# A change to a kernel

A Trainium2 kernel in raw Bass. Each change is traced through the code before it is run; then its result is given, and at the end why.

## The inputs

From the reference program:

~~~python
kernel_name = 'mk_dlrm_tower_d1_rec_r8_702ea5'
~~~

The reference program's inputs, by name, type and shape:

~~~text
r_dense_x: float32 [2048, 128]
ids: int32 [2048, 26]
tbl_0: float32 [1250, 128]
tbl_1: float32 [12500, 128]
tbl_2: float32 [1250, 128]
tbl_3: float32 [125000, 128]
tbl_4: float32 [1250, 128]
tbl_5: float32 [1250, 128]
tbl_6: float32 [1000, 128]
tbl_7: float32 [1000, 128]
tbl_8: float32 [12500, 128]
tbl_9: float32 [1000, 128]
tbl_10: float32 [1000, 128]
tbl_11: float32 [1000, 128]
tbl_12: float32 [1000, 128]
tbl_13: float32 [1250, 128]
tbl_14: float32 [12500, 128]
tbl_15: float32 [1000, 128]
tbl_16: float32 [1000, 128]
tbl_17: float32 [12500, 128]
tbl_18: float32 [12500, 128]
tbl_19: float32 [1000, 128]
tbl_20: float32 [12500, 128]
tbl_21: float32 [1250, 128]
tbl_22: float32 [1000, 128]
tbl_23: float32 [1250, 128]
tbl_24: float32 [1250, 128]
tbl_25: float32 [12500, 128]
W_top1: float32 [479, 512]
b_top1: float32 [512]
W_top2: float32 [512, 256]
b_top2: float32 [256]
W_top3: float32 [256, 1]
~~~

## The kernel

This version passes the check below. Lines that stand in the diff are not repeated here, as marked.

~~~python
from contextlib import ExitStack
import concourse.bass as bass
from concourse import mybir
F32 = mybir.dt.float32
F32R = mybir.dt.float32r
I32 = mybir.dt.int32
I16 = mybir.dt.int16
ALU = mybir.AluOpType
ACT = mybir.ActivationFunctionType
B, D, F = 2048, 128, 26
NF = F + 1
H1, H2 = 512, 256
P = 128
TILE = P
STEP = 2 * TILE
TILES, STEPS = B // TILE, B // STEP
N1, N2 = H1 // P, H2 // P
OH_FIELDS = (6, 7, 9, 10, 11, 12, 15, 16, 19, 22)
OH_ROWS = 1000
NOH = len(OH_FIELDS)
KT = -(-OH_ROWS // P)
KB = 1
UNIT = 2
# ... lines 24 to 37 stand in the diff
GBANKS = GROUPS // BANKG
GCOLS = SM * NF
DQ, DB = 4, 3
LAST_D = DQ * DB + 1
LAST_N = NF // DB
# ... lines 43 to 48 stand in the diff
    return min(P, OH_ROWS - P * k)
def tower_kernel(nc, x, ids_g, ids_oh, gathered, oh_tables, w1_pairs, w1_dense, w2, w3, b1, b2, out):
    ctx = ExitStack()
    with ctx:
        sb = lambda name, shape, dt=F32: ctx.enter_context(nc.sbuf_tensor(name, shape, dt))
        ps = lambda name, shape: ctx.enter_context(nc.psum_tensor(name, shape, F32))
        sem = lambda name: ctx.enter_context(nc.semaphore(name))
        ident = sb("ident", [P, P])
        row_i = sb("row_i", [P, KT], I32)
        row_of = sb("row_of", [P, KT])
        tab = sb("tab", [P, NOH, 2, KT, D], F32R)
        w1_sb = sb("w1_sb", [P, DB + 1, H1])
        w2_sb = sb("w2_sb", [P, N1, H2])
        w3_sb = sb("w3_sb", [P, N2])
# ... lines 63 to 87 stand in the diff
        chunk_l = sem("chunk_l")
        gram_zeroed = sem("gram_zeroed")
        onehot_made = sem("onehot_made")
        onehot_used = sem("onehot_used")
        unit_kept = sem("unit_kept")
        quad_turned = sem("quad_turned")
        quad_kept = sem("quad_kept")
        gram_done = sem("gram_done")
        gram_kept = [sem(f"gram_kept{h}") for h in range(2)]
        turn_out = [sem(f"turn_out{u}") for u in range(2)]
# ... lines 98 to 104 stand in the diff
        w3_done = sem("w3_done")
        y_made = sem("y_made")
# ... lines 107 to 113 stand in the diff
        for n in range(NOH):
            for ks in (range(0, KT // 2), range(KT // 2, KT)):
                chunks.append((n, ks))
        NCHUNKS = len(chunks)
        LOADS = [sum(1 for k in ks if chunk_rows(k) < P) + 1 for n, ks in chunks]
        def stage_of(c):
            return stage[:, 512 * (c % NSTAGE):512 * (c % NSTAGE + 1)]
        def chunk_count(c):
            return 16 * sum(LOADS[b] for b in range(c + 1) if b % NSTAGE == c % NSTAGE)
        def chunk_parts(c):
            n, ks = chunks[c]
            at = stage_of(c)
            full = [k for k in ks if chunk_rows(k) == P]
            at = at.rearrange("p (k d) -> p k d", d=D)
            a, b = full[0], full[-1] + 1
            pieces = [(oh_tables[n][P * a:P * b, :].rearrange("(k p) d -> p k d", p=P), at[:, 0:b - a, :],
                       tab[:, n, 0, a:b, :], tab[:, n, 1, a:b, :])]
            for k in ks:
                r = chunk_rows(k)
                if r < P:
                    pieces.append((oh_tables[n][P * k:P * k + r, :], at[0:r, k - a, :],
                                   tab[0:r, n, 0, k, :], tab[0:r, n, 1, k, :]))
            return pieces
        def unit_at(t, o):
            return t * UNITS + o
        def fill_at(t, o, h):
            return (t * UNITS + o) * FILLS + h
        def quad_at(tile, k):
            return tile * NQ + k
        def by_vector(e, a, b, c0, c1):
# ... lines 144 to 168 stand in the diff
            return ps_g[h % 2][0:P, 0:BANKG * GCOLS].rearrange("p (g c) -> p c g", c=GCOLS)
        @block.gpsimd
        def _(pool):
            nc.gpsimd.memset(ident[:], 0.0).then_inc(consts_made, 1)
            nc.gpsimd.iota(row_i[:], pattern=[[P, KT]], base=0, channel_multiplier=1).then_inc(consts_made, 1)
            pool.wait_ge(consts_made, 2)
            nc.gpsimd.affine_select(out=ident[:], in_=ident[:], compare_op=ALU.not_equal, fill=1.0, base=0,
                                    pattern=[[-1, P]], channel_multiplier=1).then_inc(consts_made, 1)
            def gather(tile):
                u = tile % 2
                if tile < 2:
                    pool.wait_ge(idx_in[tile], 16)
                for k, slots in enumerate(QUADS):
# ... lines 182 to 207 stand in the diff
                for src, at, _, _ in chunk_parts(c):
                    sp.dma_start(at, src).then_inc(chunk_in[c % NSTAGE], 16)
            def load_weights():
                sp.dma_start(w1_sb[0:KZ, 0:DB, :], w1_pairs).then_inc(weights_in, 16)
                sp.dma_start(w1_sb[:, DB, :], w1_dense).then_inc(weights_in, 16)
                sp.dma_start(w2_sb[:], w2).then_inc(weights_in, 16)
            def spread(tile):
                u = tile % 2
                for h in range(2):
                    sp.wait_ge(gram_kept[h], GBANKS // 2 * (tile + 1))
                if tile >= 2:
                    sp.wait_ge(z_in[u], Z_DMAS * 16 * (tile // 2))
                for s in range(S4 // 2 if tile == TILES - 1 else S4):
                    for src, to in strip_out(u, s):
                        sp.dma_start(to, src).then_inc(turn_out[u], 16)
# ... lines 223 to 236 stand in the diff
            sp.dma_start(idx[:, 1:, :], ids_g[:, 1:, :]).then_inc(idx_in[1], 16)
# ... lines 238 to 259 stand in the diff
                    load_ids(t + 2, 2)
# ... lines 261 to 267 stand in the diff
                if t + 1 < STEPS:
                    store_y(t - 1)
# ... lines 270 to 277 stand in the diff
                act.wait_ge(chunk_in[c % NSTAGE], chunk_count(c))
                for _, at, hi, _ in chunk_parts(c):
                    last = nc.scalar.copy(hi, at)
                last.then_inc(chunk_h, 1)
            def keep_unit(t, o):
                n = unit_at(t, o)
                act.wait_ge(onehot_used, fill_at(t, o, FILLS - 1) + 1)
                a = NV + UNIT * o
                nc.scalar.copy(by_vector(t % 2, a, a + UNIT, 0, STEP), ps_o[n % 2][:].rearrange("p f b -> p b f")).then_inc(unit_kept, 1)
            def keep_quad(tile, k):
                m = quad_at(tile, k)
                a, b = QUADS[k][0], QUADS[k][-1] + 1
                cols = TILE * (tile % 2)
                act.wait_ge(quad_turned, m + 1)
                nc.scalar.copy(by_vector(tile // 2 % 2, a, b, cols, cols + TILE), ps_t[m % 2][:, 0:b - a, :].rearrange("p f b -> p b f")
                               ).then_inc(quad_kept, 1)
            def keep_gram(tile):
                if tile:
                    act.wait_ge(turn_out[(tile - 1) % 2], TURN_DMAS * 16 * ((tile + 1) // 2))
                for h in range(1, GBANKS, 2):
                    act.wait_ge(gram_done, GBANKS * tile + h + 1)
                    nc.scalar.copy(gram_of(h), products_of(h)).then_inc(gram_kept[h % 2], 1)
            def layer1(t, bank):
                act.wait_ge(w1_done, 2 * t + bank + 1)
                for i in range(2):
# ... lines 303 to 311 stand in the diff
                    act.wait_ge(w3_done, t)
# ... lines 313 to 361 stand in the diff
                keep_unit(t + 1, 1)
# ... lines 363 to 369 stand in the diff
                layer1(t - 1, 1)
                keep_quad(b, 1)
# ... lines 372 to 395 stand in the diff
            act.wait_ge(z_in[1], Z_DMAS * 16 * (STEPS - 1))
# ... lines 397 to 410 stand in the diff
                dve.wait_ge(chunk_h, c + 1)
                for _, at, hi, lo in chunk_parts(c):
                    last = nc.vector.tensor_tensor(lo, at, f32(hi), ALU.subtract)
                last.then_inc(chunk_l, 1)
            def make(t, o, h):
                n = fill_at(t, o, h)
                if h == 0:
# ... lines 418 to 429 stand in the diff
                        make(t, n // FILLS, n % FILLS)
            def keep_gram(tile):
                if tile:
                    dve.wait_ge(turn_out[(tile - 1) % 2], TURN_DMAS * 16 * ((tile + 1) // 2))
                for h in range(0, GBANKS, 2):
                    dve.wait_ge(gram_done, GBANKS * tile + h + 1)
                    nc.vector.tensor_copy(gram_of(h), products_of(h)).then_inc(gram_kept[h % 2], 1)
# ... lines 437 to 457 stand in the diff
            makes(2, 0, BUFS)
            keep_gram(1)
            for t in range(1, STEPS - 1):
                a, b = 2 * t, 2 * t + 1
                makes(t + 1, BUFS, 3 * FILLS + BUFS)
                keep_gram(a)
                makes(t + 1, 3 * FILLS + BUFS, ALL)
                makes(t + 2, 0, BUFS)
                keep_y(t - 1)
                keep_gram(b)
            t, a, b = STEPS - 1, TILES - 2, TILES - 1
# ... lines 469 to 475 stand in the diff
                n = unit_at(t, o)
                if n >= 2:
                    pe.wait_ge(unit_kept, n - 1)
                if t == 0:
                    pe.wait_ge(chunk_l, 2 * UNIT * (o + 1))
                for h in range(FILLS):
                    m = fill_at(t, o, h)
                    pe.wait_ge(onehot_made, m + 1)
                    for i in range(KB):
                        k = KB * h + i
                        r = chunk_rows(k)
                        for j in range(UNIT):
# ... lines 488 to 511 stand in the diff
                    for g in range(BANKG):
                        b = cols + S4 * (BANKG * h + g)
                        for q in range(S4 // SM):
                            v = emb[t % 2][:, b + SM * q:b + SM * (q + 1), :].rearrange("p b f -> p (b f)")
                            last = nc.tensor.matmul(ps_g[h % 2][HALF_P * q:HALF_P * q + GCOLS, GCOLS * g:GCOLS * (g + 1)],
                                                    v, v, start=True, stop=True)
# ... lines 518 to 530 stand in the diff
                        pe.wait_ge(weights_in, 48)
                elif t:
# ... lines 533 to 602 stand in the diff
                unit(t + 1, 0)
                quad(a, 1)
                unit(t + 1, 1)
# ... lines 606 to 612 stand in the diff
                layer1(t - 1, 1)
                quad(b, 1)
# ... lines 615 to 642 stand in the diff
    from concourse.bass_utils import run_bass_kernel_spmd
    arrays = {name: np.ascontiguousarray(a) for name, a in inputs.items()}
# ... lines 645 to 652 stand in the diff
    a, b = np.triu_indices(NF, k=1)
    row[a, b] = row[b, a] = np.arange(pairs)
    vec = np.array(SLOT_OF)
    laid = np.zeros((KZ, DB, H1), w1.dtype)
    for blk in range(DB):
        for q in range(DQ):
            i = np.arange(NF)
            laid[q * NF + i, blk] = w1[row[vec[i], vec[(i + DB * q + blk + 1) % NF]]]
        i = LAST_N * blk + np.arange(LAST_N)
        laid[DQ * NF:, blk] = w1[row[vec[i], vec[(i + LAST_D) % NF]]]
    arrays["w1_pairs"] = laid
    arrays["w1_dense"] = np.ascontiguousarray(w1[pairs:])
    arrays["w2"] = np.ascontiguousarray(arrays.pop("W_top2").reshape(N1, P, H2).transpose(1, 0, 2))
    arrays["w3"] = np.ascontiguousarray(arrays.pop("W_top3").reshape(N2, P).T)
    arrays["b1"] = np.ascontiguousarray(arrays.pop("b_top1").reshape(N1, P).T)
    arrays["b2"] = np.ascontiguousarray(arrays.pop("b_top2").reshape(N2, P).T)
    nc = bacc.Bacc("TRN2", target_bir_lowering=False, num_devices=1, dynamic_dma_scratch_size=8192)
# ... lines 670 to 676 stand in the diff
~~~

## The check

Each version is built for the chip and then run in the instruction-level simulator with its race detector on. The run must end, and the outputs must be finite and agree with the reference within bounds. A version can fail by a data race, a semaphore race, a deadlock, NaN or inf, wrong values, a read of memory that it has not written, or a refusal by the build. The simulator fills memory that was never written with NaN and refuses most reads of bytes that still belong to an earlier tile.

## Change 1, to the kernel above

~~~diff
--- before.py
+++ after.py
@@ -24,14 +24,17 @@
 UNITS = NOH // UNIT
 FILLS = KT // KB
 BUFS = 12
+RUNS, RUN, PITCH = 3, 171, 172
+FILL = RUNS * RUN
+assert UNIT * STEP <= FILL and RUN < PITCH
 GATHERED = tuple(f for f in range(F) if f not in OH_FIELDS)
 NG = len(GATHERED)
 NV = NG + 1
 SLOT_OF = (F,) + GATHERED + OH_FIELDS
 QF = 4
-QUADS = [range(a, min(NV, a + QF)) for a in range(0, NV, QF)]
+QUADS = [range(a, a + QF) for a in range(1, NV, QF)]
 NQ = len(QUADS)
-assert NOH % UNIT == 0 and KT % KB == 0
+assert NOH % UNIT == 0 and KT % KB == 0 and NG % QF == 0
 S4, SM, HALF_P = 4, 2, 64
 GROUPS = TILE // S4
 BANKG = 8
@@ -43,6 +46,7 @@
 KZ = DQ * NF + LAST_N
 ROW_J = NF + LAST_D
 Z_DMAS = DQ + DB
+WRAP = NF - LAST_D
 TURN_DMAS = 2 * S4
 assert NF * (NF - 1) // 2 == NF * LAST_D and LAST_N * DB == NF and KZ <= P
 def chunk_rows(k):
@@ -63,25 +67,28 @@
         b1_sb = sb("b1_sb", [P, N1])
         b2_sb = sb("b2_sb", [P, N2])
         idx = sb("idx", [P, TILES, NG], I32)
-        rows = [sb(f"rows{u}", [P, NV, D]) for u in range(2)]
-        ids_b = sb("ids_b", [P, NOH, STEP], I16)
-        onehot = [sb(f"onehot{r}", [P, KB, UNIT, STEP], F32R) for r in range(BUFS)]
+        xs = [sb(f"xs{e}", [P, STEP]) for e in range(2)]
+        rows = [sb(f"rows{u}", [P, NG, D]) for u in range(2)]
+        ids_b = sb("ids_b", [P, UNITS, RUNS, PITCH], I16)
+        onehot = [sb(f"onehot{r}", [P, FILL + 1], F32R) for r in range(BUFS)]
         emb = [sb(f"emb{e}", [P, STEP, NF]) for e in range(2)]
         gram = sb("gram", [P, SM, NF, GROUPS])
-        z = sb("z", [P, 2, S4, DB, GROUPS])
+        z = [sb(f"z{e}", [P, 2, S4, DB, GROUPS]) for e in range(2)]
         h1 = sb("h1", [P, N1, STEP])
         h2 = sb("h2", [P, N2, STEP])
-        y_sb = sb("y_sb", [1, STEP])
+        y_sb = sb("y_sb", [HALF_P + 1, TILE])
         turn = [nc.dram_tensor(f"turn{u}", (S4 * NF, ROW_J * GROUPS), F32) for u in range(2)]
         ps_t = [ps(f"ps_t{i}", [P, QF, TILE]) for i in range(2)]
         ps_g = [ps(f"ps_g{i}", [P, 512]) for i in range(2)]
         ps_o = [ps(f"ps_o{i}", [P, UNIT, STEP]) for i in range(2)]
         ps_l = [ps(f"ps_l{i}", [P, 2, STEP]) for i in range(2)]
         consts_made = sem("consts_made")
+        row_made = sem("row_made")
         small_in = sem("small_in")
         idx_in = [sem(f"idx_in{i}") for i in range(2)]
         ids_in = [sem(f"ids_in{o}") for o in range(UNITS)]
         x_in = [sem(f"x_in{u}") for u in range(2)]
+        x_kept = sem("x_kept")
         rows_in = [[sem(f"rows_in{u}_{k}") for k in range(NQ)] for u in range(2)]
         chunk_in = [sem(f"chunk_in{r}") for r in range(13)]
         chunk_h = sem("chunk_h")
@@ -98,7 +105,7 @@
         z_in = [sem(f"z_in{u}") for u in range(2)]
         weights_in = sem("weights_in")
         w1_done = sem("w1_done")
-        w1_last = sem("w1_last")
+        w1_tail = sem("w1_tail")
         h1_made = sem("h1_made")
         w2_done = sem("w2_done")
         h2_made = sem("h2_made")
@@ -107,7 +114,6 @@
         y_out = sem("y_out")
         block = ctx.enter_context(nc.Block())
         f32 = lambda ap: ap.bitcast(F32)
-        x_t = x.rearrange("(t p) d -> t p d", p=TILE)
         stage = emb[1][:].rearrange("p a b -> p (a b)")
         NSTAGE = 13
         chunks = []
@@ -144,25 +150,27 @@
             return emb[e][:, c0:c1, a:b]
         def x_of(t):
             return emb[t % 2][:].rearrange("p (u g s) f -> p u s g f", u=2, s=S4)[:, :, :, :, 0]
-        def by_strip(ap):
-            return ap.rearrange("p (u s g) -> p u s g", s=S4, g=GROUPS)
         def strip_at(s):
             return HALF_P * (s // SM) + NF * (s % SM), s % SM
         def strip_out(u, s):
             p, c = strip_at(s)
             to = turn[u].ap().rearrange("(s i) n -> s i n", s=S4)
             own = gram[p:p + NF, c].rearrange("p j g -> p (j g)")
-            return [(own, to[s, :, 0:NF * GROUPS]), (own[:, 0:LAST_D * GROUPS], to[s, :, NF * GROUPS:])]
-        def z_back(u):
+            wrap = gram[p + WRAP:p + NF, c].rearrange("p j g -> p (j g)")
+            return [(own, to[s, :, 0:NF * GROUPS]), (wrap[:, 0:LAST_D * GROUPS], to[s, WRAP:, NF * GROUPS:])]
+        def z_back(tile):
             row = ROW_J * GROUPS
-            to = z[:, u].rearrange("p s d g -> p s (d g)")
+            u, e = tile % 2, tile // 2 % 2
+            to = z[e][:, u].rearrange("p s d g -> p s (d g)")
             return [(bass.AP(turn[u], (DB * q + 1) * GROUPS, [[row + GROUPS, NF], [NF * row, S4], [1, DB * GROUPS]]),
                      to[NF * q:NF * (q + 1), :, :]) for q in range(DQ)] + [
                     (bass.AP(turn[u], LAST_D * GROUPS + LAST_N * blk * (row + GROUPS),
                              [[row + GROUPS, LAST_N], [NF * row, S4], [1, GROUPS]]),
-                     z[DQ * NF:KZ, u, :, blk, :]) for blk in range(DB)]
-        def last_bank(n):
-            return (ps_o[0], ps_o[1], ps_t[0], ps_t[1])[n][:].rearrange("p a b -> p (a b)")[:, 0:STEP]
+                     z[e][DQ * NF:KZ, u, :, blk, :]) for blk in range(DB)]
+        def tail_chunk(u, n):
+            if u == 0:
+                return ps_o[0][:].rearrange("p a b -> p (a b)")[:, TILE * n:TILE * (n + 1)]
+            return (ps_o[1], ps_t[0])[n // 2][:, n % 2, 0:TILE]
         def gram_of(h):
             return gram[0:P].rearrange("p s j g -> p (s j) g")[:, :, BANKG * h:BANKG * (h + 1)]
         def products_of(h):
@@ -182,26 +190,22 @@
                     if tile >= 2:
                         pool.wait_ge(quad_turned, quad_at(tile - 2, k) + 1)
                     for v in slots:
-                        if SLOT_OF[v] == F:
-                            continue
                         nc.gpsimd.indirect_dma_start(
-                            out=rows[u][:, v, :], out_offset=None, in_=gathered[GATHERED.index(SLOT_OF[v])],
+                            out=rows[u][:, v - 1, :], out_offset=None, in_=gathered[GATHERED.index(SLOT_OF[v])],
                             in_offset=bass.IndirectOffsetOnAxis(ap=idx[:, tile, v - 1:v], axis=0),
                         ).then_inc(rows_in[u][k], 16)
             for tile in range(TILES):
                 gather(tile)
         @block.sync
         def _(sp):
-            def load_x(tile):
-                u = tile % 2
-                if tile >= 2:
-                    sp.wait_ge(quad_turned, quad_at(tile - 2, 0) + 1)
-                sp.dma_start(rows[u][:, 0, :], x_t[tile]).then_inc(x_in[u], 16)
+            def load_x(t):
+                if t >= 2:
+                    sp.wait_ge(w1_done, 2 * (t - 1))
+                sp.dma_start(xs[t % 2][:], x[t]).then_inc(x_in[t % 2], 16)
             def load_ids(t, o):
                 if t:
                     sp.wait_ge(onehot_made, fill_at(t - 1, o, FILLS - 1) + 1)
-                fs = slice(UNIT * o, UNIT * (o + 1))
-                sp.dma_start(ids_b[:, fs, :], ids_oh[t, fs, :].partition_broadcast(P)).then_inc(ids_in[o], 16)
+                sp.dma_start(ids_b[:, o], ids_oh[t, o].partition_broadcast(P)).then_inc(ids_in[o], 16)
             def load_chunk(c):
                 if c >= NSTAGE:
                     sp.wait_ge(chunk_l, c - NSTAGE + 1)
@@ -223,14 +227,20 @@
             def fetch_z(tile):
                 u = tile % 2
                 t = tile // 2
-                if t:
-                    sp.wait_ge(w1_done, 2 * t)
+                if t >= 2:
+                    sp.wait_ge(w1_done, 2 * (t - 1))
                 sp.wait_ge(turn_out[u], TURN_DMAS * 16 * (tile // 2 + 1))
-                for src, to in z_back(u)[:DQ] if tile == TILES - 1 else z_back(u):
+                for src, to in z_back(tile)[:DQ] if tile == TILES - 1 else z_back(tile):
                     sp.dma_start(to, src).then_inc(z_in[u], 16)
             def store_y(t):
                 sp.wait_ge(y_made, t + 1)
-                sp.dma_start(out.rearrange("b o -> o b")[:, STEP * t:STEP * (t + 1)], y_sb[:]).then_inc(y_out, 16)
+                for u in range(2):
+                    sp.dma_start(out.rearrange("b o -> o b")[:, STEP * t + TILE * u:STEP * t + TILE * (u + 1)],
+                                 y_sb[HALF_P * u:HALF_P * u + 1, :]).then_inc(y_out, 16)
+            def store_tail(u):
+                sp.wait_ge(y_made, STEPS + u)
+                a = STEP * (STEPS - 1) + TILE * u
+                sp.dma_start(out.rearrange("b o -> o b")[:, a:a + TILE], y_sb[HALF_P * u:HALF_P * u + 1, :]).then_inc(y_out, 16)
             sp.dma_start(idx[:, 0, :], ids_g[:, 0, :]).then_inc(idx_in[0], 16)
             for c in range(4):
                 load_chunk(c)
@@ -238,22 +248,17 @@
             load_x(0)
             for c in range(4, NCHUNKS):
                 load_chunk(c)
-                if c == 12:
-                    load_x(1)
+            load_x(1)
             load_weights()
-            load_x(2)
             for o in range(UNITS):
                 load_ids(1, o)
             spread(0)
             fetch_z(0)
-            load_x(3)
             for o in range(UNITS):
                 load_ids(2, o)
             for t in range(1, STEPS):
                 spread(2 * t - 1)
                 fetch_z(2 * t - 1)
-                if t + 1 < STEPS:
-                    load_x(2 * t + 2)
                 if t + 2 < STEPS:
                     load_ids(t + 2, 0)
                     load_ids(t + 2, 1)
@@ -261,7 +266,7 @@
                 spread(2 * t)
                 fetch_z(2 * t)
                 if t + 1 < STEPS:
-                    load_x(2 * t + 3)
+                    load_x(t + 1)
                 if t + 2 < STEPS:
                     load_ids(t + 2, 3)
                     load_ids(t + 2, 4)
@@ -270,8 +275,9 @@
             spread(TILES - 1)
             fetch_z(TILES - 1)
             store_y(STEPS - 2)
-            store_y(STEPS - 1)
-            sp.wait_ge(y_out, 16 * STEPS)
+            store_tail(0)
+            store_tail(1)
+            sp.wait_ge(y_out, 32 * STEPS)
         @block.scalar
         def _(act):
             def chunk(c):
@@ -303,9 +309,6 @@
                     n = 2 * bank + i
                     nc.scalar.activation(h1[:, n, :], ps_l[bank][:, i, :], ACT.Relu, bias=b1_sb[:, n:n + 1]
                                          ).then_inc(h1_made, 1)
-            def last_layer1(n):
-                act.wait_ge(w1_last, n + 1)
-                nc.scalar.activation(h1[:, n, :], last_bank(n), ACT.Relu, bias=b1_sb[:, n:n + 1]).then_inc(h1_made, 1)
             def layer2(t):
                 act.wait_ge(w2_done, t + 1)
                 if t:
@@ -313,49 +316,60 @@
                 for n in range(N2):
                     last = nc.scalar.activation(h2[:, n, :], ps_l[0][:, n, :], ACT.Relu, bias=b2_sb[:, n:n + 1])
                 last.then_inc(h2_made, 1)
+            def tail_layer1(u):
+                for half in range(2):
+                    act.wait_ge(w1_tail, 2 * u + (half if u else 1) + 1)
+                    for n in range(2 * half, 2 * half + 2):
+                        nc.scalar.activation(h1[:, n, TILE * u:TILE * (u + 1)], tail_chunk(u, n), ACT.Relu,
+                                             bias=b1_sb[:, n:n + 1]).then_inc(h1_made, 1)
+            def tail_layer2(u):
+                act.wait_ge(w2_done, STEPS + u)
+                act.wait_ge(w3_done, STEPS - 1 + u)
+                for n in range(N2):
+                    last = nc.scalar.activation(h2[:, n, TILE * u:TILE * (u + 1)], ps_l[0][:, n, TILE * u:TILE * (u + 1)],
+                                                ACT.Relu, bias=b2_sb[:, n:n + 1])
+                last.then_inc(h2_made, 1)
+            def keep_x(t):
+                act.wait_ge(x_in[t % 2], 16 * (t // 2 + 1))
+                nc.scalar.copy(x_of(t), xs[t % 2][:].rearrange("p (u s g) -> p u s g", s=S4, g=GROUPS)).then_inc(x_kept, 1)
             for o in range(UNITS):
-                fs = slice(UNIT * o, UNIT * (o + 1))
-                act.dma_start(ids_b[:, fs, :], ids_oh[0, fs, :].partition_broadcast(P)).then_inc(ids_in[o], 16)
+                act.dma_start(ids_b[:, o], ids_oh[0, o].partition_broadcast(P)).then_inc(ids_in[o], 16)
             for dst, src in ((b1_sb, b1), (b2_sb, b2), (w3_sb, w3)):
                 act.dma_start(dst[:], src).then_inc(small_in, 16)
-            act.wait_ge(consts_made, 2)
-            nc.scalar.copy(row_of[:], row_i[:]).then_inc(consts_made, 1)
-            act.wait_ge(small_in, 48)
             def chunks_to(a, b):
                 for c in range(a, b):
                     chunk(c)
-            chunks_to(0, 4)
+            chunks_to(0, 6)
+            keep_x(0)
+            chunks_to(6, 10)
+            keep_unit(0, 0)
             keep_quad(0, 0)
-            chunks_to(4, 6)
-            keep_unit(0, 0)
-            chunks_to(6, 8)
+            chunks_to(10, 14)
+            keep_unit(0, 1)
             keep_quad(0, 1)
-            chunks_to(8, 11)
-            keep_unit(0, 1)
+            chunks_to(14, 17)
             keep_quad(0, 2)
-            chunks_to(11, 15)
             keep_unit(0, 2)
+            chunks_to(17, NCHUNKS)
             keep_quad(0, 3)
-            keep_quad(0, 4)
-            chunks_to(15, 19)
+            keep_unit(0, 3)
             keep_quad(1, 0)
-            keep_unit(0, 3)
-            chunks_to(19, NCHUNKS)
             keep_unit(0, 4)
             keep_gram(0)
             keep_quad(1, 1)
             act.wait_ge(chunk_l, NCHUNKS)
             keep_unit(1, 0)
+            keep_unit(1, 1)
             keep_quad(1, 2)
-            keep_unit(1, 1)
+            keep_unit(1, 2)
             keep_quad(1, 3)
-            keep_unit(1, 2)
-            keep_quad(1, 4)
             keep_unit(1, 3)
             keep_unit(1, 4)
             keep_gram(1)
+            act.wait_ge(small_in, 48)
             for t in range(1, STEPS - 1):
                 a, b = 2 * t, 2 * t + 1
+                keep_x(t)
                 keep_quad(a, 0)
                 keep_unit(t + 1, 0)
                 keep_quad(a, 1)
@@ -363,7 +377,6 @@
                 keep_quad(a, 2)
                 keep_unit(t + 1, 2)
                 keep_quad(a, 3)
-                keep_quad(a, 4)
                 layer1(t - 1, 0)
                 keep_gram(a)
                 keep_quad(b, 0)
@@ -372,24 +385,22 @@
                 keep_unit(t + 1, 3)
                 keep_quad(b, 2)
                 layer2(t - 1)
+                keep_unit(t + 1, 4)
                 keep_quad(b, 3)
-                keep_unit(t + 1, 4)
-                keep_quad(b, 4)
                 keep_gram(b)
             t, a, b = STEPS - 1, TILES - 2, TILES - 1
-            keep_quad(a, 0)
-            keep_quad(a, 1)
-            keep_quad(a, 2)
-            keep_quad(a, 3)
-            keep_quad(a, 4)
+            keep_x(t)
+            for k in range(NQ):
+                keep_quad(a, k)
             keep_gram(a)
+            layer1(t - 1, 0)
+            layer1(t - 1, 1)
             keep_quad(b, 0)
             keep_quad(b, 1)
-            layer1(t - 1, 0)
+            layer2(t - 1)
             keep_quad(b, 2)
-            layer1(t - 1, 1)
+            tail_layer1(0)
             keep_quad(b, 3)
-            keep_quad(b, 4)
             keep_gram(b)
             for h in range(2):
                 act.wait_ge(gram_kept[h], GBANKS // 2 * TILES)
@@ -397,14 +408,13 @@
             for s in range(S4 // 2, S4):
                 for src, to in strip_out(1, s):
                     act.dma_start(to, src).then_inc(turn_out[1], 16)
-            layer2(t - 1)
-            act.wait_ge(w1_done, 2 * t)
+            act.wait_ge(w1_done, 2 * (t - 1))
             act.wait_ge(turn_out[1], TURN_DMAS * 16 * STEPS)
-            for src, to in z_back(1)[DQ:]:
+            for src, to in z_back(TILES - 1)[DQ:]:
                 act.dma_start(to, src).then_inc(z_in[1], 16)
-            for n in range(N1):
-                last_layer1(n)
-            layer2(t)
+            tail_layer2(0)
+            tail_layer1(1)
+            tail_layer2(1)
         @block.vector
         def _(dve):
             def chunk(c):
@@ -418,12 +428,10 @@
                     dve.wait_ge(ids_in[o], 16 * t + 16)
                 if n >= BUFS:
                     dve.wait_ge(onehot_used, n - BUFS + 1)
-                for i in range(KB):
-                    k = KB * h + i
-                    r = chunk_rows(k)
-                    last = nc.vector.tensor_scalar(onehot[n % BUFS][0:r, i], ids_b[0:r, UNIT * o:UNIT * (o + 1), :],
-                                                   row_of[0:r, k:k + 1], None, ALU.is_equal)
-                last.then_inc(onehot_made, 1)
+                r = chunk_rows(h)
+                nc.vector.tensor_scalar(onehot[n % BUFS][0:r, 0:FILL].rearrange("p (a b) -> p a b", a=RUNS),
+                                        ids_b[0:r, o, :, 0:RUN], row_of[0:r, h:h + 1], None, ALU.is_equal
+                                        ).then_inc(onehot_made, 1)
             def makes(t, first, end):
                 if t < STEPS:
                     for n in range(first, end):
@@ -437,21 +445,33 @@
             def keep_y(t):
                 dve.wait_ge(w3_done, t + 1)
                 if t:
-                    dve.wait_ge(y_out, 16 * t)
-                nc.vector.tensor_copy(y_sb[:].rearrange("p (u g s) -> p u s g", g=GROUPS, s=S4),
-                                      by_strip(ps_l[1][0:1, 0, :])).then_inc(y_made, 1)
+                    dve.wait_ge(y_out, 32 * t)
+                for u in range(2):
+                    last = by_item(u)
+                last.then_inc(y_made, 1)
+            def by_item(u):
+                p = HALF_P * u
+                return nc.vector.tensor_copy(y_sb[p:p + 1, :].rearrange("p (g s) -> p s g", s=S4),
+                                             ps_l[1][p:p + 1, 0, 0:TILE].rearrange("p (s g) -> p s g", s=S4))
+            def keep_tail(u):
+                dve.wait_ge(w3_done, STEPS + u)
+                if u == 0:
+                    dve.wait_ge(y_out, 32 * (STEPS - 1))
+                by_item(u).then_inc(y_made, 1)
+            dve.wait_ge(consts_made, 2)
+            nc.vector.tensor_copy(row_of[:], row_i[:]).then_inc(row_made, 1)
             for i in range(2):
                 nc.vector.memset(ps_g[i][:], 0.0).then_inc(gram_zeroed, 1)
-            dve.wait_ge(consts_made, 4)
+            dve.wait_ge(row_made, 1)
             per = NCHUNKS // UNITS
             ALL = UNITS * FILLS
-            makes(0, 0, BUFS)
+            makes(0, 0, FILLS)
             for c in range(per):
                 chunk(c)
             for c in range(per, NCHUNKS):
+                n = FILLS // per * c
+                makes(0, n, n + FILLS // per)
                 chunk(c)
-                n = BUFS + FILLS // per * (c - per)
-                makes(0, n, min(ALL, n + FILLS // per))
             makes(1, 0, BUFS)
             keep_gram(0)
             makes(1, BUFS, ALL)
@@ -469,7 +489,8 @@
             keep_gram(a)
             keep_gram(b)
             keep_y(t - 1)
-            keep_y(t)
+            keep_tail(0)
+            keep_tail(1)
         @block.tensor
         def _(pe):
             def unit(t, o):
@@ -488,24 +509,22 @@
                             for part in range(2):
                                 last = nc.tensor.matmul(
                                     ps_o[n % 2][:, j, :], tab[0:r, UNIT * o + j, part, k, :],
-                                    onehot[m % BUFS][0:r, i, j, :], start=(k, j, part) == (0, 0, 0),
+                                    onehot[m % BUFS][0:r, STEP * j:STEP * (j + 1)], start=(k, j, part) == (0, 0, 0),
                                     stop=(k, j, part) == (KT - 1, UNIT - 1, 1), skip_group_check=True)
                     last.then_inc(onehot_used, 1)
             def quad(tile, k):
                 u, m = tile % 2, quad_at(tile, k)
                 if m >= 2:
                     pe.wait_ge(quad_kept, m - 1)
-                if k == 0:
-                    pe.wait_ge(x_in[u], 16 * (tile // 2 + 1))
-                n = sum(1 for v in QUADS[k] if SLOT_OF[v] != F)
-                pe.wait_ge(rows_in[u][k], 16 * n * (tile // 2 + 1))
+                pe.wait_ge(rows_in[u][k], 16 * QF * (tile // 2 + 1))
                 for i, v in enumerate(QUADS[k]):
-                    last = nc.tensor.transpose(ps_t[m % 2][:, i, :], rows[u][:, v, :], ident[:])
+                    last = nc.tensor.transpose(ps_t[m % 2][:, i, :], rows[u][:, v - 1, :], ident[:])
                 last.then_inc(quad_turned, 1)
             def products(tile):
                 t, cols = tile // 2, TILE * (tile % 2)
                 pe.wait_ge(quad_kept, quad_at(tile, NQ - 1) + 1)
                 pe.wait_ge(unit_kept, unit_at(t, UNITS - 1) + 1)
+                pe.wait_ge(x_kept, t + 1)
                 for h in range(GBANKS):
                     if tile or h >= 2:
                         pe.wait_ge(gram_kept[h % 2], (GBANKS * tile + h) // 2)
@@ -518,13 +537,12 @@
                     last.then_inc(gram_done, 1)
             def w1_part(n, blk):
                 return w1_sb[0:P if blk == DB else KZ, blk, P * n:P * (n + 1)]
-            def z_part(blk, a, b):
-                return z[0:KZ, a:b, :, blk, :].rearrange("p u s g -> p (u s) g")
+            def z_part(t, blk, a, b):
+                return z[t % 2][0:KZ, a:b, :, blk, :].rearrange("p u s g -> p (u s) g")
             def layer1(t, bank):
                 if bank == 0:
                     for u in range(2):
                         pe.wait_ge(z_in[u], Z_DMAS * 16 * (t + 1))
-                    pe.wait_ge(quad_kept, quad_at(2 * t + 1, 0) + 1)
                     if t:
                         pe.wait_ge(h2_made, t)
                     else:
@@ -533,70 +551,78 @@
                     pe.wait_ge(y_made, t)
                 for i in range(2):
                     for blk in range(DB):
-                        nc.tensor.matmul(ps_l[bank][:, i, :], w1_part(2 * bank + i, blk), z_part(blk, 0, 2),
+                        nc.tensor.matmul(ps_l[bank][:, i, :], w1_part(2 * bank + i, blk), z_part(t, blk, 0, 2),
                                          start=blk == 0, stop=False)
-                    last = nc.tensor.matmul(by_strip(ps_l[bank][:, i, :]), w1_part(2 * bank + i, DB), x_of(t),
+                    last = nc.tensor.matmul(ps_l[bank][:, i, :], w1_part(2 * bank + i, DB), xs[t % 2][:],
                                             start=False, stop=True)
                 last.then_inc(w1_done, 1)
-            def last_layer1():
-                t = STEPS - 1
+            def tail_x(u):
                 for n in range(N1):
-                    nc.tensor.matmul(by_strip(last_bank(n)), w1_part(n, DB), x_of(t), start=True, stop=False,
-                                     skip_group_check=True)
-                pe.wait_ge(z_in[0], Z_DMAS * 16 * STEPS)
+                    nc.tensor.matmul(tail_chunk(u, n), w1_part(n, DB), xs[(STEPS - 1) % 2][:, TILE * u:TILE * (u + 1)],
+                                     start=n == 0 or (u, n) == (1, 2), stop=False, skip_group_check=True)
+            def tail_z(u):
+                pe.wait_ge(z_in[u], Z_DMAS * 16 * STEPS)
                 for n in range(N1):
                     for blk in range(DB):
-                        nc.tensor.matmul(last_bank(n)[:, 0:TILE], w1_part(n, blk), z_part(blk, 0, 1),
-                                         start=False, stop=False, skip_group_check=True)
-                pe.wait_ge(z_in[1], Z_DMAS * 16 * STEPS)
-                for n in range(N1):
-                    for blk in range(DB):
-                        last = nc.tensor.matmul(last_bank(n)[:, TILE:STEP], w1_part(n, blk), z_part(blk, 1, 2),
+                        last = nc.tensor.matmul(tail_chunk(u, n), w1_part(n, blk), z_part(STEPS - 1, blk, u, u + 1),
                                                 start=False, stop=blk == DB - 1, skip_group_check=True)
-                    last.then_inc(w1_last, 1)
+                    if n % 2:
+                        last.then_inc(w1_tail, 1)
             def layer2(t):
-                if t == STEPS - 1:
-                    pe.wait_ge(h2_made, t)
                 for c in range(N1):
-                    pe.wait_ge(h1_made, 4 * t + (c + 1 if t == STEPS - 1 else max(c + 1, 2)))
+                    pe.wait_ge(h1_made, N1 * t + max(c + 1, 2))
                     for n in range(N2):
                         last = nc.tensor.matmul(ps_l[0][:, n, :], w2_sb[:, c, P * n:P * (n + 1)], h1[:, c, :],
                                                 start=(c, n) == (0, 0), stop=(c, n) == (N1 - 1, N2 - 1),
                                                 skip_group_check=True)
                 last.then_inc(w2_done, 1)
+            def tail_layer2(u):
+                pe.wait_ge(h2_made, STEPS - 1 + u)
+                cols = slice(TILE * u, TILE * (u + 1))
+                for c in range(N1):
+                    pe.wait_ge(h1_made, N1 * (STEPS - 1 + u) + c + 1)
+                    for n in range(N2):
+                        last = nc.tensor.matmul(ps_l[0][:, n, cols], w2_sb[:, c, P * n:P * (n + 1)], h1[:, c, cols],
+                                                start=(c, n) == (0, 0), stop=(c, n) == (N1 - 1, N2 - 1),
+                                                skip_group_check=True)
+                last.then_inc(w2_done, 1)
+            def outputs(us):
+                for n in range(N2):
+                    for u in us:
+                        last = nc.tensor.matmul(ps_l[1][HALF_P * u:HALF_P * u + 1, 0, 0:TILE], w3_sb[:, n:n + 1],
+                                                h2[:, n, TILE * u:TILE * (u + 1)], start=n == 0, stop=n == N2 - 1,
+                                                skip_group_check=True)
+                last.then_inc(w3_done, 1)
             def layer3(t):
                 pe.wait_ge(h2_made, t + 1)
-                if t == STEPS - 1:
-                    pe.wait_ge(y_made, t)
-                for n in range(N2):
-                    last = nc.tensor.matmul(ps_l[1][0:1, 0, :], w3_sb[:, n:n + 1], h2[:, n, :],
-                                            start=n == 0, stop=n == N2 - 1)
-                last.then_inc(w3_done, 1)
-            pe.wait_ge(consts_made, 4)
+                outputs(range(2))
+            def tail_layer3(u):
+                pe.wait_ge(h2_made, STEPS + u)
+                pe.wait_ge(y_made, STEPS - 1 + u)
+                outputs([u])
+            pe.wait_ge(consts_made, 3)
             pe.wait_ge(gram_zeroed, 2)
-            pe.wait_ge(small_in, 48)
+            unit(0, 0)
             quad(0, 0)
-            unit(0, 0)
+            unit(0, 1)
             quad(0, 1)
-            unit(0, 1)
             quad(0, 2)
             unit(0, 2)
             quad(0, 3)
-            quad(0, 4)
+            unit(0, 3)
             quad(1, 0)
-            unit(0, 3)
             unit(0, 4)
             products(0)
             quad(1, 1)
             unit(1, 0)
+            unit(1, 1)
             quad(1, 2)
-            unit(1, 1)
+            unit(1, 2)
             quad(1, 3)
-            unit(1, 2)
-            quad(1, 4)
             unit(1, 3)
             unit(1, 4)
             products(1)
+            pe.wait_ge(small_in, 48)
             for t in range(1, STEPS - 1):
                 a, b = 2 * t, 2 * t + 1
                 quad(a, 0)
@@ -606,7 +632,6 @@
                 quad(a, 2)
                 unit(t + 1, 2)
                 quad(a, 3)
-                quad(a, 4)
                 layer1(t - 1, 0)
                 products(a)
                 quad(b, 0)
@@ -615,28 +640,31 @@
                 unit(t + 1, 3)
                 quad(b, 2)
                 layer2(t - 1)
+                unit(t + 1, 4)
                 quad(b, 3)
-                unit(t + 1, 4)
-                quad(b, 4)
                 layer3(t - 1)
                 products(b)
             t, a, b = STEPS - 1, TILES - 2, TILES - 1
             for k in range(NQ):
                 quad(a, k)
             products(a)
+            layer1(t - 1, 0)
+            layer1(t - 1, 1)
             quad(b, 0)
             quad(b, 1)
-            layer1(t - 1, 0)
+            layer2(t - 1)
+            tail_x(0)
             quad(b, 2)
-            layer1(t - 1, 1)
+            layer3(t - 1)
+            tail_z(0)
             quad(b, 3)
-            quad(b, 4)
             products(b)
-            layer2(t - 1)
-            layer3(t - 1)
-            last_layer1()
-            layer2(t)
-            layer3(t)
+            tail_x(1)
+            tail_layer2(0)
+            tail_layer3(0)
+            tail_z(1)
+            tail_layer2(1)
+            tail_layer3(1)
 def kernel(**inputs):
     import numpy as np
     import concourse.bacc as bacc
@@ -645,8 +673,12 @@
     ids = arrays.pop("ids")
     assert ids.dtype == np.int32 and max(OH_ROWS, 1) < 1 << 15
     low = ids.view(np.int16).reshape(B, F, 2)[:, list(OH_FIELDS), 0]
-    arrays["ids_oh"] = np.ascontiguousarray(low.reshape(STEPS, STEP, NOH).transpose(0, 2, 1))
+    low = low.reshape(STEPS, STEP, NOH).transpose(0, 2, 1).reshape(STEPS, UNITS, UNIT * STEP)
+    low = np.pad(low, ((0, 0), (0, 0), (0, FILL - UNIT * STEP))).reshape(STEPS, UNITS, RUNS, RUN)
+    arrays["ids_oh"] = np.ascontiguousarray(np.pad(low, ((0, 0), (0, 0), (0, 0), (0, PITCH - RUN))))
     arrays["ids_g"] = np.ascontiguousarray(ids[:, list(GATHERED)].reshape(TILES, P, NG).transpose(1, 0, 2))
+    x = arrays.pop("r_dense_x").reshape(STEPS, 2, GROUPS, S4, D)
+    arrays["x"] = np.ascontiguousarray(x.transpose(0, 4, 1, 3, 2).reshape(STEPS, D, STEP))
     w1 = arrays.pop("W_top1")
     pairs = NF * (NF - 1) // 2
     row = np.zeros((NF, NF), np.int64)
@@ -670,7 +702,7 @@
     ap = {name: nc.dram_tensor(name, a.shape, mybir.dt.from_np(a.dtype), kind="ExternalInput").ap()
           for name, a in arrays.items()}
     out = nc.dram_tensor("y", (B, 1), F32, kind="ExternalOutput").ap()
-    tower_kernel(nc, ap["r_dense_x"], ap["ids_g"], ap["ids_oh"], [ap[f"tbl_{f}"] for f in GATHERED],
+    tower_kernel(nc, ap["x"], ap["ids_g"], ap["ids_oh"], [ap[f"tbl_{f}"] for f in GATHERED],
                  [ap[f"tbl_{f}"] for f in OH_FIELDS], ap["w1_pairs"], ap["w1_dense"],
                  ap["w2"], ap["w3"], ap["b1"], ap["b2"], out)
     return run_bass_kernel_spmd(nc, [arrays], core_ids=[0]).results[0]["y"]
~~~

### Trace

1. The hunks, in order.
   - Constants: RUNS, RUN, PITCH = 3, 171, 172 and FILL = 513. QUADS starts at slot 1, so NQ goes from 5 to 4. WRAP = 14.
   - Buffers: `xs`, `rows` with NG slots, `ids_b`, `onehot` with 514 columns, two `z`, and `y_sb` as [65,128]. Semaphores `row_made`, `x_kept`, `w1_tail`.
   - Helpers: `strip_out` writes a shorter wrap, `z_back(tile)` chooses z[e], and `tail_chunk` replaces `last_bank`.
   - Pool: the dense slot leaves the gather. SP: new `load_x`, a looser `fetch_z` wait, two stores per step, `store_tail`.
   - ACT: `keep_x`, the tail functions, a new prologue order. DVE: the row_of copy, fills in three runs, `by_item`, `keep_tail`.
   - PE: dense x comes from `xs`, outputs go to partitions 0 and 64, and the last step is split into two tiles. Host: ids padded, x transposed.

2. Space, in bytes per partition. tab 81920, w1 8192, w2 4096, ident 512, row_i and row_of 64, w3/b1/b2 32, idx 1024, xs 2048, rows 16384, ids_b 5160, onehot 12*2056 = 24672, emb 55296, gram 6912, z 6144, h1 4096, h2 2048, y 512. The sum is 219112. Rounding each buffer up to 32 bytes adds 376, giving 219488. The Trainium skill's SBUF page gives 224 KiB = 229376 active less the descriptor scratch. The build sets that scratch to 8192, which leaves about 221,000. It fits by about 1,500. PSUM tensors are unchanged.

3. One-hot fills. The host pads 512 ids to 513, cuts them into 3 runs of 171 and pads each run to 172. DVE reads `ids_b[0:r, o, :, 0:RUN]` as [r,3,171] and writes columns 0:513 as [r,3,171]. Flat position 256j+b is field j, item b. PE reads `STEP * j:STEP * (j + 1)`, ending at 512. Column 512 is a spare and column 513 is never read. The shapes match.

4. Does row_of still exist before its first use? DVE waits `consts_made` 2. Pool itself waits for 2 before affine_select, so 2 means memset and iota. DVE then waits `row_made` 1. PE waits 3, the new total. Closed.

5. Gather. QUADS are 1-4, 5-8, 9-12 and 13-16; `v - 1` spans 0..15 of rows. Each sends 4 DMAs, 64 counts, and PE waits `16 * QF * (tile // 2 + 1)`. Reuse waits `quad_turned` of tile-2. No index leaves the buffer.

6. Prologue deadlock? NCHUNKS = 20 and per = 4. DVE makes fills 0..7, chunks 0..3, then fills 2c and 2c+1 ahead of chunk c, ending at 39 for c=19.
   - c=6: fill 12 needs onehot_used 1; unit(0,0) needs chunk_l 4, already there.
   - c=14: fill 28 needs used 17, the first fill of unit(0,2). That unit needs chunk_l 12 and unit_kept 1, and quad(0,2) ahead of it needs quad_kept 1. ACT does both keeps after chunk 9.
   - c=18: fill 36 needs used 25, unit(0,3). It needs chunk_l 16 and unit_kept 2; quad(0,3) ahead needs quad_kept 2. ACT does these before chunk 14.
   - ACT's keep_unit(0,2) before chunk 17 needs used 24; fills 16..23 are made by c=11.
   
   Every wait has an earlier source.

7. Can keep_x overwrite staged chunks or live emb? `stage` is emb[1], and keep_x(0) writes emb[0]. keep_x(1) follows `act.wait_ge(chunk_l, NCHUNKS)`. keep_x(2) writes emb[0] after ACT's keep_gram(1) waited gram_done 8, all products of step 0. The same holds for later steps. products waits `x_kept` t+1, so column 0 is present.

8. xs reuse. load_x(t) waits `w1_done` 2(t-1), both banks of layer1(t-2). PE reached those after x_kept t-1, so ACT's read is covered too. Middle trip: SP t=3 loads x(4) after w1_done 6, reached by layer1(2,1) on PE in trip 3; nothing there needs x(4). Last: load_x(7) in trip 6. The host order is (u s g), equal to z's columns, and x_of maps it back to items.

9. The turn wrap now leaves rows 0..13 unwritten in columns 27..39. Is any of it read? z_back reads row i at columns i+1..i+12, and i+13 in the last block. Row 13 reaches column 26; rows from 14 are written through 39, and row 26 reaches 39. Nothing unwritten is read.

10. z now has a looser wait. fetch_z for step t overwrites z[t%2], last read by layer1(t-2), and waits w1_done 2(t-1). For steps 0 and 1 the buffers are fresh. Could early completions of tile 2t satisfy the wait on z_in for tile 2t-2? spread(2t) first waits z_in at 112t, so all old increments precede new ones. Closed by that wait.

11. Output layout. At n=0 both `outputs` matmuls carry start, at partitions 0 and 64 of one bank. The PSUM page limits the clear to the quadrants written, so quadrants 0 and 2 are independent. MATMULs complete in program order, so one increment on the last covers both. DVE copies 0 to 0 and 64 to 64, (s g) into (g s). y_out is 32 per step; keep_y(t) waits 32t.

12. Tail accumulation. tail_chunk(0,n) fills ps_o[0] with four 128-column parts; start only at n=0, so later parts find clear bits and overwrite. Tile 1 uses ps_o[1] for n=0,1 and ps_t[0] for n=2,3; starts fall at n=0 and n=2, once per bank. products(14) waited unit_kept 40, freeing ps_o; products(15) waited quad_kept 64, freeing ps_t[0]. A collision with ACT? For u=0 both halves wait w1_tail 2, the whole bank; for u=1 they wait 3 and 4 on separate banks.

13. Tail counts.
    - PE: layer3(6) gives w3_done 7. tail_layer2(0) waits h2_made 7 and h1_made 29..32, giving w2_done 8. ACT then gives h2_made 8.
    - tail_layer3(0) waits y_made 7 (keep_y(6)), giving w3_done 8. tail_z(1) gives w1_tail 3 and 4; tail_layer2(1) waits h2_made 8 and h1_made 33..36.
    - ACT tail_layer2(1) waits w2_done 9 and w3_done 8. tail_layer3(1) waits y_made 8.
    - DVE keep_tail(0) waits y_out 224, also covering row 64. The total is 256 = 32*8.
    
    ACT reaches tail_layer1(0) before keep_quad(15,3), and PE issues tail_z(0) before quad(15,3). tail_z(0) needs only tile 14's z, and keep_gram(14) is past. No cycle.

14. The moved `small_in` waits on ACT and PE stand before the first layer1 and layer3. The removed quad_kept wait in layer1 protected the old emb read, which is gone.

15. No fault stands. The riskiest new access is the earlier fetch into the second z, closed by `sp.wait_ge(w1_done, 2 * (t - 1))` with spread's z_in wait. The remaining risk is the narrow SBUF margin and the hand-ordered prologue. The forecast is a pass.

Verdict before the run: it passes the check (chance of passing: 88 in 100).

### Result

The version passed the check. It also gave the right result on a Trainium2 chip.

## Why change 1 passed

A near version failed with a data race:

~~~text
PsumBankConflict: PSUM bank conflict (core 0): Activation READ(ps_o0) and the earlier PE WRITE(ps_o0) both use PSUM bank 4, partitions 0-31, and nothing orders them: the earlier instruction is PE instruction #2704 and engine Activation is only synchronized with PE instructions through #2698.
Prior Instruction I-6008 :  PE Matmult out=[dt.float32@ps_o0_set+384:[[512, 128], [1, 128]]] in=[dt.float32@z1_set+64:[[768, 117], [96, 4], [1, 32]], dt.float32@w1_sb_set+1408:[[2048, 117], [1, 128]]] start_tensor_calc=False stop_tensor_calc=True tile_size=(128, 128) tile_position=(0, 0)  update:S[w1_tail]++1
[cut]
~~~

From that version to this one:

~~~diff
--- before.py
+++ after.py
@@ -319,5 +319,5 @@
             def tail_layer1(u):
                 for half in range(2):
-                    act.wait_ge(w1_tail, 2 * u + half + 1)
+                    act.wait_ge(w1_tail, 2 * u + (half if u else 1) + 1)
                     for n in range(2 * half, 2 * half + 2):
                         nc.scalar.activation(h1[:, n, TILE * u:TILE * (u + 1)], tail_chunk(u, n), ACT.Relu,
@@ -560,5 +560,5 @@
                 for n in range(N1):
                     nc.tensor.matmul(tail_chunk(u, n), w1_part(n, DB), xs[(STEPS - 1) % 2][:, TILE * u:TILE * (u + 1)],
-                                     start=True, stop=False, skip_group_check=True)
+                                     start=n == 0 or (u, n) == (1, 2), stop=False, skip_group_check=True)
             def tail_z(u):
                 pe.wait_ge(z_in[u], Z_DMAS * 16 * STEPS)
~~~

It holds because tile 0's first-layer tail packs four 128-column chunks into the single bank `ps_o[0]`, and ACT reads none of them until PE has finished the last. `tail_z` raises `w1_tail` after n=1 and again after n=3. The wait `2 * u + (half if u else 1) + 1` gives 2 for both halves at u=0. At u=1 it gives 3 and 4, which is safe because n=0,1 lie in `ps_o[1]` and n=2,3 in `ps_t[0]`.

The near version waited `2 * u + half + 1`, which is 1 for half 0. Its message shows this: ACT read `ps_o0` while synchronized only through PE instruction #2698. The unordered write at +384, #2704, is chunk n=3's last matmul. Six matmuls separate them, three each for n=2 and n=3, so #2698 is n=1's last. The columns differ, but the rule, from the message and the PSUM page, goes by bank and quadrant.

The other hunk guards the same bank. With `start=True` on every chunk, each start would clear the bits of earlier chunks, and `tail_z` would overwrite their dense part. That fault alone was not run. The PSUM page gives the rule. `start=n == 0 or (u, n) == (1, 2)` starts each bank once.

The trace in hindsight. Step 12 decided it: it placed the four chunks in one bank, counted one start per bank, and closed the ACT collision with "For u=0 both halves wait w1_tail 2". Steps 6 and 13 traced the hand-ordered prologue and tail to the end. The pass settles the doubts left in step 15: the build accepted the space margin that step 2 put at about 1,500 bytes, and the reordered prologue did not deadlock. The chip run also gave the right result. Step 15 named the second `z` as the riskiest access, while the near run broke at the `ps_o[0]` wait that step 12 had closed.

To carry over. When a tail keeps several accumulation chunks open at once in the same quadrants of one PSUM bank, check that the reader's wait covers the last write there or that PE's later writes wait for the reader, and that no matmul there after the first carries start.
